# A change to a kernel

A Trainium2 kernel in Tile for eight cores. Each change is traced through the code before it is run; then its result is given, and at the end why.

## The inputs

From the reference program:

~~~python
kernel_name = 'mk_hybrid_d1_jaxref_r8_379b2b'
~~~

The reference program's inputs, by name, type and shape, before any split over the cores:

~~~text
L0_attn_a_x: bfloat16 [4, 512, 128]
L0_attn_a_Wq: bfloat16 [128, 128]
L0_attn_a_Wk: bfloat16 [128, 128]
L0_attn_a_Wv: bfloat16 [128, 128]
L0_attn_a_Wo: bfloat16 [128, 128]
L0_attn_a_bo: bfloat16 [128]
L0_attn_b_A: bfloat16 [256, 16]
L0_attn_b_Bm: bfloat16 [256, 16]
L0_attn_b_Cm: bfloat16 [16, 256]
L0_attn_b_Dv: bfloat16 [256]
L0_attn_b_W_dt: bfloat16 [256, 1]
L0_attn_b_conv_w: bfloat16 [256, 1, 3]
L0_attn_b_W_in: bfloat16 [512, 128]
L0_attn_b_W_out: bfloat16 [128, 256]
L0_ffn_Wg: bfloat16 [8, 128]
L0_ffn_bg: bfloat16 [8]
L0_ffn_bias: bfloat16 [8]
L0_ffn_W1: bfloat16 [8, 512, 128]
L0_ffn_b1: bfloat16 [8, 512]
L0_ffn_W2: bfloat16 [8, 128, 512]
L0_ffn_b2: bfloat16 [8, 128]
L0_ffn_Ws1: bfloat16 [512, 128]
L0_ffn_bs1: bfloat16 [512]
L0_ffn_Ws2: bfloat16 [128, 512]
L0_ffn_bs2: bfloat16 [128]
~~~

## The kernel

This version passes the check below.

~~~python
import ml_dtypes
import numpy as np
from concourse import bass, mybir
from concourse.kernels.custom_comms.operand import DstId, remote_transfer
from concourse.libnrt import (
    PhysicalAddress,
    get_dma_mask_from_physical,
    logical_to_physical_core_id,
)
BF = mybir.dt.bfloat16
F32 = mybir.dt.float32
AF = mybir.ActivationFunctionType
OP = mybir.AluOpType
AX = mybir.AxisListType
EPS = 1e-5
THR = 1.0
K_ID, K_NEG, K_HM, K_DM, K_N = 0, 128, 256, 272, 288
C_I0, C_I1, C_COS1, C_SIN1, C_N1 = 0, 128, 256, 768, 1280
D_COS2, D_SIN2, D_SOB, D_SPA, D_SOA, D_SPB, D_SIG, D_N2 = 0, 384, 768, 770, 772, 774, 776, 784
SLOTS = ((3, 1), (0, 1), (2, 0), (3, 2), (1, 0))
def input_shard_spec():
    return {"L0_attn_a_x": (("core_a", "core_b"), None, None)}
def build_consts():
    k = np.zeros((128, K_N), np.float32)
    k[:, K_ID : K_ID + 128] = np.eye(128)
    k[:, K_NEG : K_NEG + 128] = np.tril(np.full((128, 128), -80000.0), -1)
    for h in range(16):
        k[h * 8 : h * 8 + 8, K_HM + h] = 1
        for o in (0, 8):
            k[(64 if h < 8 else 0) + h % 8 + o, K_DM + h] = 1
    c1 = np.zeros((2, 128, C_N1), np.float32)
    c2 = np.zeros((2, 128, D_N2), np.float32)
    inv = 1.0 / 10000.0 ** (np.arange(0, 8, 2, dtype=np.float32) / 8)
    for s in range(2):
        c1[s, :, C_I0 : C_I0 + 128] = np.eye(128) * (1 - s)
        c1[s, :, C_I1 : C_I1 + 128] = np.eye(128) * s
        def table(fn, slots):
            pos = np.concatenate([SLOTS[i][s] * 128 + np.arange(128, dtype=np.float32) for i in slots])
            return fn(pos[None, :] * inv[(np.arange(128) % 8) // 2][:, None])
        c1[s, :, C_COS1 : C_COS1 + 512] = table(np.cos, (0, 1, 1, 2))
        c1[s, :, C_SIN1 : C_SIN1 + 512] = table(np.sin, (0, 1, 1, 2))
        c2[s, :, D_COS2 : D_COS2 + 384] = table(np.cos, (3, 3, 4))
        c2[s, :, D_SIN2 : D_SIN2 + 384] = table(np.sin, (3, 3, 4))
        if s == 0:
            c2[s, 0, D_SPA + 1] = 1
            c2[s, 1, D_SPB + 0] = 1
        else:
            c2[s, 1, D_SPA + 0] = 1
            c2[s, 0, D_SPB + 1] = 1
            c2[s, 0, D_SOB + 1] = 1
            c2[s, 127, D_SOA + 0] = 1
        c2[s, :, D_SIG] = s
        c2[s, :, D_SIG + 1] = 1 - s
    cv = lambda a: a.astype(ml_dtypes.bfloat16)
    return cv(k), cv(c1.reshape(256, C_N1)), cv(c2.reshape(256, D_N2))
def send_arms(tc):
    for arm in tc.SwitchCoreId([mybir.EngineType.Pool], n=512):
        rank = arm.logical % 8
        base = arm.logical - rank
        def to(r, base=base, arm=arm):
            dst = logical_to_physical_core_id(base + r, arm.node_id_4, trn_type="TRN2")
            pa = PhysicalAddress.from_phys(dst)
            src = logical_to_physical_core_id(arm.logical, arm.node_id_4, trn_type="TRN2")
            mask = get_dma_mask_from_physical(src, dst)
            return DstId(rid=pa.rid, pnc=pa.pnc), [1 << b for b in range(16) if mask >> b & 1]
        yield rank, to
def kernel(tc, ins, outs):
    nc = tc.nc
    x = ins["L0_attn_a_x"]
    out = outs[0]
    P = lambda n: ins["L0_attn_a_" + n]
    S = lambda n: ins["L0_attn_b_" + n]
    Fi = lambda n: ins["L0_ffn_" + n]
    k0, k1, k2 = build_consts()
    kc0 = nc.inline_tensor(k0, "kc0")
    kc1 = nc.inline_tensor(k1, "kc1")
    kc2 = nc.inline_tensor(k2, "kc2")
    ydr = nc.dram_tensor("ydr", [4, 512, 128], BF)
    V, A, G, T, SP = nc.vector, nc.scalar, nc.gpsimd, nc.tensor, nc.sync
    with (
        tc.manual_schedule(),
        tc.sbuf_pool(name="w", bufs=1) as wp,
        tc.sbuf_pool(name="t", bufs=2) as tp,
        tc.sbuf_pool(name="h", bufs=5) as hp,
        tc.sbuf_pool(name="p", bufs=4) as pp_,
        tc.psum_pool(name="big", bufs=2) as pbig,
        tc.psum_pool(name="sa0", bufs=1) as psa0,
        tc.psum_pool(name="sa1", bufs=1) as psa1,
        tc.psum_pool(name="sb0", bufs=1) as psb0,
        tc.psum_pool(name="sb1", bufs=1) as psb1,
    ):
        cnt = [0]
        def big():
            cnt[0] += 1
            return pbig.tile([128, 1024], F32, name=f"big{cnt[0]}", tag="big")
        turn, held = [0, 0], [False]
        def sm(j, dt=F32):
            cnt[0] += 1
            skip(j)
            k = 1 if held[0] and j == 0 else turn[j]
            return ((psa0, psa1), (psb0, psb1))[j][k].tile(
                [128, 512 if dt == F32 else 1024], dt, name=f"s{cnt[0]}", tag=f"s{j}{k}"
            )
        def skip(j):
            turn[j] = 1 - turn[j]
        def W(shape, dt, name):
            return wp.tile(shape, dt, name=name)
        def mm(o, l, r, st=True, sp=True):
            return T.matmul(o, lhsT=l, rhs=r, start=st, stop=sp, skip_group_check=True)
        xb = W([128, 4, 128], BF, "xb")
        kc = W([128, K_N], BF, "kc")
        c1 = W([128, C_N1], BF, "c1")
        c2 = W([128, D_N2], BF, "c2")
        wT = W([128, 4, 128], BF, "wT")
        W1T = W([128, 9, 512], BF, "W1T")
        W2T = W([128, 4, 9, 128], BF, "W2T")
        WinT = W([128, 512], BF, "WinT")
        w0 = W([128, 9, 512], BF, "w0")
        WoutT = W([128, 2, 128], BF, "WoutT")
        CmT = W([128, 2, 16], BF, "CmT")
        SP.dma_start(out=xb[:], in_=x[0].rearrange("(b p) d -> p b d", p=128))
        for i, n in enumerate(("Wq", "Wk", "Wv")):
            SP.dma_start_transpose(out=wT[:, i : i + 1, :], in_=P(n)[:, :])
        SP.dma_start_transpose(out=W1T[:, 8:9, :], in_=Fi("Ws1")[:, :])
        SP.dma_start_transpose(
            out=W1T[:, 0:8, :].rearrange("p e h -> p (e h)").unsqueeze(1),
            in_=Fi("W1")[:, :, :].rearrange("e h d -> (e h) d"),
        )
        SP.dma_start_transpose(out=wT[:, 3:4, :], in_=P("Wo")[:, :])
        SP.dma_start_transpose(out=W2T[:, :, 8, :], in_=Fi("Ws2")[:, :])
        for a in range(3):
            SP.dma_start(
                out=w0[:, 3 * a : 3 * a + 3, :].rearrange("p e h -> p (e h)"),
                in_=W1T[0:1, 3 * a : 3 * a + 3, :].rearrange("p e h -> p (e h)").unsqueeze(1).to_broadcast([1, 128, 1536]),
            )
        SP.dma_start_transpose(out=WinT[:].unsqueeze(1), in_=S("W_in")[:, :])
        SP.dma_start_transpose(out=WoutT[:], in_=S("W_out")[:, :])
        SP.dma_start_transpose(out=CmT[:], in_=S("Cm")[:, :])
        for e in (0, 4):
            SP.dma_start_transpose(
                out=W2T[:, :, e : e + 4, :].rearrange("p a e d -> p a (e d)"),
                in_=Fi("W2")[e : e + 4, :, :].rearrange("e d h -> (e d) h"),
            )
        s_ = A.partition_id() & 1
        A.dma_start(out=c1[:], in_=kc1[bass.ds(s_ * 128, 128), :])
        A.preload_act_table(AF.Exp)
        A.dma_start(out=c2[:], in_=kc2[bass.ds(s_ * 128, 128), :])
        G.dma_start(out=kc[:], in_=kc0[:, :])
        boB = W([128, 128], BF, "boB")
        G.dma_start(out=boB[:], in_=P("bo")[:].partition_broadcast(128))
        Wgn = W([8, 128], BF, "Wgn")
        G.dma_start(out=Wgn[:], in_=Fi("Wg")[:, :])
        gb = W([8, 2], BF, "gb")
        G.dma_start(out=gb[:, 0:1], in_=Fi("bg")[:].unsqueeze(1))
        G.dma_start(out=gb[:, 1:2], in_=Fi("bias")[:].unsqueeze(1))
        mhalf = W([128, 4], F32, "mhalf")
        V.memset(mhalf[:], -0.5)
        wz = W([128, 512], BF, "wz")
        V.memset(wz[:], 0.0)
        warm = sm(1)
        def keep_warm(n, to=None):
            for _ in range(n):
                mm((to or warm)[:, 0:512], wz[:, 0:128], wz[:])
        keep_warm(9)
        b2z = W([128, 128], BF, "b2z")
        V.memset(b2z[:], 0.0)
        CmZ = W([96, 2, 256], BF, "CmZ")
        V.memset(CmZ[:], 0.0)
        Va = W([128, 5, 16, 9], BF, "Va")
        V.memset(Va[:, 0:3, :, 8:9], 1.0)
        QA = W([128, 16, 256], BF, "QA")
        QB = W([128, 16, 128], BF, "QB")
        KL = W([128, 256], BF, "KL")
        KH = W([128, 2, 256], BF, "KH")
        V.memset(QA[64:128, 0:8, :], 0.0)
        V.memset(QB[64:128, 0:8, :], 0.0)
        G.memset(KL[64:128, :], 0.0)
        G.memset(KH[0:64, 1, :], 0.0)
        A.copy(out=QA[0:64, 8:16, :], in_=wz[0:64, 0:256].unsqueeze(1).to_broadcast([64, 8, 256]))
        gram = sm(1)
        for i in range(2):
            mm(gram[:, i * 128 : (i + 1) * 128], wT[:, i, :], wT[:, i, :])
        gsq = W([128, 256], BF, "gsq")
        A.activation(out=gsq[:], in_=gram[:, 0:256], func=AF.Square)
        A.copy(out=QB[0:64, 8:16, :], in_=wz[0:64, 0:128].unsqueeze(1).to_broadcast([64, 8, 128]))
        ST = {}
        def stats_tile(e, tag, nb):
            st = ST[tag] = W([128, nb, 9], F32, f"st{tag}")
            e.memset(st[:], 0.0)
            e.memset(st[:, :, 8:9], 128 * EPS)
        for tag in ("a0", "a1"):
            stats_tile(V, tag, 2)
        def stats(src, nb, tag, between=None):
            st = ST[tag]
            mv = tp.tile([128, nb, 2], F32, name=f"mv{tag}", tag=f"mv{nb}")
            rs = tp.tile([128, nb], F32, name=f"rs{tag}", tag=f"rs{nb}")
            for j in range(nb):
                V.bn_stats(out=st[:, j, 0:6], in_=src[:, j, :])
            if between:
                between()
            for j in range(nb):
                V.bn_aggr(out=mv[:, j, :], in_=st[:, j, :])
            G.tensor_tensor(out=rs[:], in0=mv[:, :, 1], in1=mhalf[:, 0:nb], op=OP.pow)
            return mv, rs
        def normed(dst, src, mv, rs, j):
            return V.tensor_scalar(
                out=dst, in0=src, scalar1=mv[:, j, 0:1], scalar2=rs[:, j : j + 1], op0=OP.subtract, op1=OP.mult
            )
        ident = kc[:, K_ID : K_ID + 128]
        lo = stats(xb[:, 0:2, :], 2, "a0")
        hi = stats(xb[:, 2:4, :], 2, "a1")
        HM = W([128, 16, 128], BF, "HM")
        G.tensor_copy(out=HM[:], in_=kc[:, K_HM : K_HM + 16].unsqueeze(2).to_broadcast([128, 16, 128]))
        AB = W([128, 2, 2, 16], BF, "AB")
        G.dma_start(out=AB[:, 0], in_=S("A")[:, :].rearrange("(a p) n -> p a n", p=128))
        G.dma_start(out=AB[:, 1], in_=S("Bm")[:, :].rearrange("(a p) n -> p a n", p=128))
        Wdt = W([128, 2, 2], BF, "Wdt")
        G.dma_start(out=Wdt[:, 0, :], in_=S("W_dt")[:, :].rearrange("(a p) o -> p (a o)", p=128))
        xh = W([128, 4, 128], BF, "xh")
        def norm_in(*blocks):
            for b in blocks:
                normed(xh[:, b, :], xb[:, b, :], *(lo, hi)[b // 2], b % 2)
        norm_in(0, 1)
        wR = W([128, 2, 64, 2], BF, "wR")
        wv = wT[:, 0:2, :].rearrange("p w (i two) -> p w i two", two=2)
        V.tensor_scalar(out=wR[:, :, :, 0], in0=wv[:, :, :, 1], scalar1=-1.0, scalar2=None, op0=OP.mult)
        V.tensor_copy(out=wR[:, :, :, 1], in_=wv[:, :, :, 0])
        norm_in(3, 2)
        wq, wk = wT[:, 0, :], wT[:, 1, :]
        wqr, wkr = (wR[:, i].rearrange("p i t -> p (i t)") for i in range(2))
        sg = W([128, 2], F32, "sg")
        V.tensor_copy(out=sg[:], in_=c2[:, D_SIG : D_SIG + 2])
        for i in range(2):
            V.tensor_copy(out=Va[:, 3 + i, :, 8:9], in_=sg[:, i : i + 1].unsqueeze(1).to_broadcast([128, 16, 1]))
        Fq = sm(1)
        for i in range(2):
            mm(Fq[:, i * 16 : (i + 1) * 16], gsq[:, i * 128 : (i + 1) * 128], kc[:, K_HM : K_HM + 16], i == 0, True)
        ones = W([128, 1], BF, "ones")
        V.memset(ones[:], 1.0)
        Fm = W([128, 2, 16], BF, "Fm")
        Fs = W([1, 32], F32, "Fs")
        ok = W([1, 16], F32, "ok")
        safe = W([1, 1], mybir.dt.int32, "safe")
        xs1 = big()
        xs2 = sm(0)
        for i in (1, 0, 2, 3, 4):
            o = xs1[:, i * 128 : (i + 1) * 128] if i < 3 else xs2[:, (i - 3) * 128 : (i - 2) * 128]
            b0, b1 = SLOTS[i]
            mm(o, xh[:, b0, :], c1[:, C_I0 : C_I0 + 128], True, False)
            mm(o, xh[:, b1, :], c1[:, C_I1 : C_I1 + 128], False, True)
        V.tensor_tensor(
            out=Fm[:], in0=Fq[:, 0:32].rearrange("p (i h) -> p i h", i=2),
            in1=kc[:, K_HM : K_HM + 16].unsqueeze(1).to_broadcast([128, 2, 16]), op=OP.mult,
        )
        Ft = sm(1)
        mm(Ft[0:1, 0:32], ones[:], Fm[:].rearrange("p i h -> p (i h)"))
        xT1 = W([128, 384], BF, "xT1")
        xT2 = W([128, 256], BF, "xT2")
        A.copy(out=xT1[:], in_=xs1[:, 0:384])
        V.tensor_copy(out=xT2[:], in_=xs2[:, 0:256])
        V.tensor_copy(out=Fs[:], in_=Ft[0:1, 0:32])
        V.scalar_tensor_tensor(
            out=ok[:], in0=Fs[:, 0:16], scalar=(16.0 / 70.0) ** 4, in1=Fs[:, 16:32], op0=OP.mult, op1=OP.mult
        )
        V.tensor_scalar(out=ok[:], in0=ok[:], scalar1=THR, scalar2=None, op0=OP.is_le)
        V.tensor_reduce(out=safe[:], in_=ok[:], axis=AX.X, op=OP.min)
        qk1 = W([128, 512], BF, "qk1")
        q2 = W([128, 128], BF, "q2")
        pr1, pm1, pq2 = sm(1), big(), big()
        for pp, a, b in ((pr1, wqr, wkr), (pm1, wq, wk)):
            mm(pp[:, 0:256], a, xT1[:, 0:256])
            mm(pp[:, 256:512], b, xT1[:, 128:384])
        for o, a, b in ((0, wqr, wkr), (512, wq, wk)):
            mm(pq2[:, o : o + 128], a, xT2[:, 0:128])
            mm(pq2[:, o + 128 : o + 384], b, xT2[:, 0:256])
        vp = sm(0)
        for i, xv in enumerate((xT1[:, 128:256], xT1[:, 256:384], xT2[:, 0:128], xT2[:, 128:256])):
            mm(vp[:, i * 128 : (i + 1) * 128], xv, wT[:, 2, :])
        vh = lambda i: vp[:, i * 128 : (i + 1) * 128].rearrange("p (h d) -> p h d", h=16)
        r1 = [W([128, 512], BF, f"r1{i}") for i in range(3)]
        r2 = [W([128, 384], BF, f"r2{i}") for i in range(4)]
        A.copy(out=r1[0][:], in_=pr1[:])
        V.tensor_tensor(out=r1[1][:], in0=pm1[:, 0:512], in1=c1[:, C_COS1 : C_COS1 + 512], op=OP.mult)
        safe_r = nc.values_load(
            safe[0:1, 0:1], engines=[mybir.EngineType.PE, mybir.EngineType.DVE],
            skip_runtime_bounds_check_because="only compared with zero",
        )
        V.tensor_tensor(out=r1[2][:], in0=r1[0][:], in1=c1[:, C_SIN1 : C_SIN1 + 512], op=OP.mult)
        V.tensor_tensor(out=qk1[:], in0=r1[1][:], in1=r1[2][:], op=OP.add)
        A.copy(out=r2[0][:], in_=pq2[:, 0:384])
        A.copy(out=r2[1][:], in_=pq2[:, 512:896])
        G.tensor_copy(out=KH[:, 0, :], in_=qk1[:, 256:512])
        G.dma_start(out=Wdt[:, 1, :], in_=S("Dv")[:].rearrange("(a p) -> p a", p=128))
        cwB = W([128, 256, 3], BF, "cwB")
        G.dma_start(
            out=cwB[:].rearrange("p e k -> p (e k)"),
            in_=S("conv_w")[:, :, :].rearrange("e o k -> (e o k)").partition_broadcast(128),
        )
        DvB = W([128, 256], BF, "DvB")
        G.dma_start(out=DvB[:], in_=S("Dv")[:].partition_broadcast(128))
        Winn = W([128, 2, 128], BF, "Winn")
        G.dma_start(out=Winn[:], in_=S("W_in")[256:512, :].rearrange("(a p) d -> p a d", p=128))
        def rope2():
            V.tensor_tensor(out=r2[2][:], in0=r2[0][:], in1=c2[:, D_SIN2 : D_SIN2 + 384], op=OP.mult)
            V.tensor_tensor(out=r2[3][:], in0=r2[1][:], in1=c2[:, D_COS2 : D_COS2 + 384], op=OP.mult)
            V.tensor_tensor(out=q2[:], in0=r2[2][:, 0:128], in1=r2[3][:, 0:128], op=OP.add)
            V.tensor_tensor(out=KL[0:64, :], in0=r2[2][0:64, 128:384], in1=r2[3][0:64, 128:384], op=OP.add)
            yield
            V.tensor_tensor(out=KH[64:128, 1, :], in0=r2[2][64:128, 128:384], in1=r2[3][64:128, 128:384], op=OP.add)
        def half(h0):
            return slice(0, 64) if h0 < 8 else slice(64, 128)
        def maskA(h0, n):
            r = half(h0)
            V.tensor_tensor(
                out=QA[r, h0 : h0 + n, :].rearrange("p h (b c) -> p h b c", b=2),
                in0=qk1[r, 0:256].rearrange("p (b c) -> p b c", b=2).unsqueeze(1).to_broadcast([64, n, 2, 128]),
                in1=HM[r, h0 : h0 + n, :].unsqueeze(2).to_broadcast([64, n, 2, 128]),
                op=OP.mult,
            )
        def maskB(h0, n):
            r = half(h0)
            V.tensor_tensor(
                out=QB[r, h0 : h0 + n, :], in0=q2[r, :].unsqueeze(1).to_broadcast([64, n, 128]),
                in1=HM[r, h0 : h0 + n, :], op=OP.mult,
            )
        keys = [
            [c[:, i * 128 : (i + 1) * 128] for c in cs for i in range(2)]
            for cs in ((qk1[:, 256:512], KL[:]), (KH[:, 0, :], KH[:, 1, :]))
        ]
        K_A, K_O2, K_B, K_O1 = range(4)
        neg = kc[:, K_NEG : K_NEG + 128]
        def softexp(sp, name):
            pT = pp_.tile([128, 8, 128], BF, name=name, tag="pT")
            n = 8 // len(sp)
            for i, t in enumerate(sp):
                A.activation(
                    out=pT[:, i * n : (i + 1) * n, :].rearrange("p u c -> p (u c)"), in_=t[:], func=AF.Exp, scale=0.125
                )
            return pT
        def score_tiles(i):
            return [sm(1), sm(1)] if i % 3 == 2 else [big()]
        def unit(sp, u):
            n = 8 // len(sp)
            return sp[u // n][:, u % n * 128 : (u % n + 1) * 128]
        def scoresA(g):
            sp = score_tiles(g)
            for i in range(4):
                h = 4 * g + i
                kk = keys[h // 8]
                mm(unit(sp, 2 * i), kk[K_A], QA[:, h, 128:256], True, False)
                mm(unit(sp, 2 * i), ident, neg, False, True)
                mm(unit(sp, 2 * i + 1), kk[K_O2], QA[:, h, 0:128])
            return sp
        def valuesA(g, pT):
            for i in range(4):
                h = 4 * g + i
                mm(oA[:, :, h, :], pT[:, 2 * i + 1, :], Va[:, 3:5, h, :], g == 0 and i == 0, False)
                mm(oA[:, 0, h, :], pT[:, 2 * i, :], Va[:, 0, h, :], False, True)
        keysB = (K_A, K_B, K_O1)
        def scoresB(g):
            sp = score_tiles(4 + g)
            for i in range(8):
                h, k = divmod(8 * g + i, 3)
                mm(unit(sp, i), keys[h // 8][keysB[k]], QB[:, h, :], True, k != 1)
                if k == 1:
                    mm(unit(sp, i), ident, neg, False, True)
            return sp
        def valuesB(g, pT):
            for i in range(8):
                h, k = divmod(8 * g + i, 3)
                mm(oB[:, h, :], pT[:, i, :], Va[:, k, h, :], False, k == 2)
        x1 = W([128, 2, 128], F32, "x1")
        obs = W([128, 16, 9], F32, "obs")
        WgT = W([128, 8], BF, "WgT")
        Wg2 = W([8, 128], BF, "Wg2")
        gc = W([8, 1], F32, "gc")
        def gate_weights():
            V.tensor_copy(out=gc[:], in_=Wgn[:, 0:1])
            V.tensor_scalar(out=Wg2[:], in0=Wgn[:], scalar1=gc[:], scalar2=None, op0=OP.subtract)
            V.tensor_tensor(out=Wg2[:, 0:1], in0=gb[:, 0:1], in1=gb[:, 1:2], op=OP.add)
        def gate_weights_T():
            pt = sm(0, BF)
            T.transpose(out=pt[:, 0:8], in_=Wg2[:], identity=ident[0:8, 0:8])
            V.tensor_copy(out=WgT[:], in_=pt[:, 0:8])
        A.copy(out=Va[:, 0, :, 0:8], in_=vh(0))
        for i in range(2):
            A.activation(out=Va[:, 3 + i, :, 0:8], in_=vh(1), func=AF.Copy, scale=sg[:, i : i + 1])
        A.copy(out=Va[:, 1:3, :, 0:8], in_=vp[:, 256:512].rearrange("p (b h d) -> p b h d", b=2, h=16))
        def true_max():
            MA = W([128, 256], BF, "MA")
            MB = W([128, 512], BF, "MB")
            for h in range(0, 16, 4):
                maskA(h, 4)
            for _ in rope2():
                pass
            maskB(0, 8)
            maskB(8, 8)
            pt = sm(1, BF)
            T.transpose(out=pt[:, 0:128], in_=neg, identity=ident)
            V.memset(MB[:], 0.0)
            V.tensor_copy(out=MA[:, 0:128], in_=pt[:, 0:128])
            V.tensor_copy(out=MB[:, 256:384], in_=pt[:, 0:128])
            for o, c in ((MA, 1), (MB, 0)):
                V.tensor_scalar(
                    out=o[:, 128:256], in0=sg[:, c : c + 1].to_broadcast([128, 128]), scalar1=-80000.0, scalar2=None,
                    op0=OP.mult,
                )
            bt = big()
            mx = W([128, 3, 16], F32, "mx")
            for g in range(4):
                for i in range(4):
                    o = bt[:, i * 256 : (i + 1) * 256]
                    mm(o, QA[:, 4 * g + i, 128:256], qk1[:, 256:512], True, False)
                    mm(o, ident, MA[:], False, True)
                    V.tensor_reduce(out=mx[:, 0, 4 * g + i : 4 * g + i + 1], in_=o, axis=AX.X, op=OP.max)
            for g in range(8):
                for i in range(2):
                    o = bt[:, i * 512 : (i + 1) * 512]
                    q = QB[:, 2 * g + i, :]
                    mm(o[:, 0:256], q, qk1[:, 256:512], True, False)
                    mm(o[:, 256:512], q, KL[:] if g < 4 else KH[:, 1, :], False, False)
                    mm(o, ident, MB[:], False, True)
                    V.tensor_reduce(out=mx[:, 1, 2 * g + i : 2 * g + i + 1], in_=o, axis=AX.X, op=OP.max)
            V.tensor_scalar(out=mx[:, 2, :], in0=mx[:, 0, :], scalar1=sg[:, 0:1], scalar2=None, op0=OP.mult)
            V.scalar_tensor_tensor(
                out=mx[:, 2, :], in0=mx[:, 1, :], scalar=sg[:, 1:2], in1=mx[:, 2, :], op0=OP.mult, op1=OP.add
            )
            MT = W([128, 3, 128], BF, "MT")
            V.memset(MT[:], 0.0)
            for c, h in ((64, 0), (0, 8)):
                V.tensor_scalar(out=MT[:, :, c : c + 8], in0=mx[:, :, h : h + 8], scalar1=-1.0, scalar2=None, op0=OP.mult)
                V.scalar_tensor_tensor(
                    out=MT[:, :, c + 8 : c + 16], in0=mx[:, :, h : h + 8], scalar=-1.0, in1=MT[:, :, c : c + 8],
                    op0=OP.mult, op1=OP.subtract,
                )
            pt = sm(1, BF)
            for i in range(3):
                T.transpose(out=pt[:, i * 128 : (i + 1) * 128], in_=MT[:, i, :], identity=ident)
            for r, h in ((slice(64, 80), slice(0, 8)), (slice(0, 16), slice(8, 16))):
                for i, o in enumerate((QA[:, :, 128:256], QB[:, :, :], QA[:, :, 0:128])):
                    V.tensor_tensor(
                        out=o[r, h, :], in0=pt[r, i * 128 : (i + 1) * 128].unsqueeze(1).to_broadcast([16, 8, 128]),
                        in1=kc[r, K_DM + h.start : K_DM + h.stop].unsqueeze(2).to_broadcast([16, 8, 128]), op=OP.mult,
                    )
            V.memset(qk1[64:80, 256:512], 1.0)
            V.memset(KL[64:80, :], 1.0)
            V.memset(KH[0:16, :, :], 1.0)
        with tc.If(safe_r == 0):
            true_max()
        maskA(0, 2)
        maskA(2, 2)
        sps = [scoresA(0)]
        maskA(4, 4)
        maskA(8, 4)
        maskA(12, 4)
        rope_b = rope2()
        next(rope_b)
        maskB(0, 8)
        next(rope_b, None)
        maskB(8, 8)
        skip(0)
        held[0] = True
        ov = psa0.tile([128, 512], F32, name="ov", tag="s00")
        oA = ov[:, 0:288].rearrange("p (b h d) -> p b h d", b=2, h=16)
        oB = ov[:, 288:432].rearrange("p (h d) -> p h d", h=16)
        W1p = W([128, 9, 512], BF, "W1p")
        units = [(e, t) for e in range(9) for t in range(4)]
        groups = [units[i : i + 8] for i in range(0, 36, 8)]
        xt = [[W([128, 128], BF, f"xt{f}{j}") for j in range(2)] for f in range(2)]
        wr = [[W([128, 128], BF, f"wr{f}{j}") for j in range(2)] for f in range(2)]
        def frames():
            tags = ("f00", "f01", "s0", "s1", "f10", "f11")
            st = W([128, 6, 9], F32, "stn")
            G.memset(st[:], 0.0)
            G.memset(st[:, :, 8:9], 128 * EPS)
            for i, tag in enumerate(tags):
                ST[tag] = st[:, i : i + 1, :]
            for f in range(2):
                for j in range(2):
                    G.memset(xt[f][j][:, 0:1], 1.0)
                    G.memset(wr[f][j][:], 0.0)
                    G.memset(wr[f][j][:, 8:9], 1.0)
        def post_attn(j):
            rec = tp.tile([128, 16, 1], F32, name=f"rec{j}", tag="rec")
            at = tp.tile([128, 128], BF, name=f"at{j}", tag="at")
            if j == 0:
                o = oA[:, 0]
            else:
                tot = W([128, 16, 9], F32, "tot")
                V.tensor_tensor(out=tot[:], in0=oB, in1=obs[:], op=OP.add)
                o = tot[:]
            V.reciprocal(out=rec[:], in_=o[:, :, 8:9])
            V.tensor_tensor(
                out=at[:].rearrange("p (h d) -> p h d", h=16), in0=o[:, :, 0:8], in1=rec[:].to_broadcast([128, 16, 8]),
                op=OP.mult,
            )
            if j == 0:
                V.tensor_copy(out=obs[:], in_=oA[:, 1])
            yield
            pt = sm(j, BF)
            T.transpose(out=pt[:, 0:128], in_=at[:], identity=ident)
            atT = tp.tile([128, 128], BF, name=f"atT{j}", tag="atT")
            V.tensor_copy(out=atT[:], in_=pt[:, 0:128])
            yield
            po = sm(j)
            b0, b1 = SLOTS[3 if j else 1]
            mm(po[:, 0:128], c1[:, C_I0 : C_I0 + 128], xb[:, b0, :], True, False)
            mm(po[:, 0:128], c1[:, C_I1 : C_I1 + 128], xb[:, b1, :], False, False)
            mm(po[:, 0:128], atT[:], wT[:, 3, :], False, True)
            V.tensor_tensor(out=x1[:, j, :], in0=po[:, 0:128], in1=boB[:], op=OP.add)
        class FFN:
            def __init__(self, f, j, xin, xout):
                self.f, self.j, self.xin, self.xout = f, j, xin, xout
                self.tag = f"{f}{j}"
                self.hs, self.hb, self.po = {}, {}, {}
                self.side = []
            def norm(self):
                f, j = self.f, self.j
                mv, rs = stats(self.xin[:, j : j + 1, :], 1, "f" + self.tag)
                yield
                normed(xt[f][j][:, 1:128], self.xin[:, j, 1:128], mv, rs, 0)
                yield
                pt = sm(j, BF)
                T.transpose(out=pt[:, 0:128], in_=xt[f][j][:], identity=ident)
                self.xT = W([128, 128], BF, f"xT{self.tag}")
                V.tensor_copy(out=self.xT[:], in_=pt[:, 0:128])
            def logits(self):
                j = self.j
                lg = sm(j)
                mm(lg[:, 0:8], self.xT[:], WgT[:])
                self.ls = tp.tile([128, 8], F32, name=f"ls{self.tag}", tag="ls")
                self.m8 = tp.tile([128, 8], F32, name=f"m8{self.tag}", tag="m8")
                V.tensor_copy(out=self.ls[:], in_=lg[:, 0:8])
                V.max(out=self.m8[:], in_=self.ls[:])
            def gates_a(self):
                self.th = th = tp.tile([128, 8], F32, name=f"th{self.tag}", tag="th")
                A.activation(out=th[:], in_=self.ls[:], func=AF.Tanh, scale=0.5)
            def gates_parts(self):
                f, j, th = self.f, self.j, self.th
                self.wf = W([128, 8], F32, f"wf{self.tag}")
                self.sum = W([128, 128], F32, f"acc{self.tag}")
                V.tensor_scalar(out=th[:], in0=th[:], scalar1=0.5, scalar2=0.5, op0=OP.mult, op1=OP.add)
                yield
                V.scalar_tensor_tensor(
                    out=self.wf[:], in0=self.ls[:], scalar=self.m8[:, 1:2], in1=th[:], op0=OP.is_ge, op1=OP.mult
                )
                yield
                V.tensor_copy(out=wr[f][j][:, 0:8], in_=self.wf[:])
            def gates(self):
                for _ in self.gates_parts():
                    pass
            def gates_T(self):
                f, j = self.f, self.j
                pw = sm(1 - j, BF)
                T.transpose(out=pw[:, 0:128], in_=wr[f][j][:], identity=ident)
                self.wrT = W([128, 128], BF, f"wrT{self.tag}")
                V.tensor_copy(out=self.wrT[:], in_=pw[:, 0:128])
            def up(self, g):
                self.up_mm(g)
                self.up_act(g)
            def up_mm(self, g, lo=0, hi=8):
                hb = self.hb[g] = big()
                for i, (e, t) in enumerate(groups[g]):
                    if lo <= i < hi:
                        mm(hb[:, i * 128 : (i + 1) * 128], W1p[:, e, t * 128 : (t + 1) * 128], self.xT[:])
            def up_act(self, g, lo=0, hi=8):
                hi, hb = min(hi, len(groups[g])), self.hb[g]
                if lo == 0:
                    self.ht = hp.tile([128, 8, 128], BF, name=f"h{self.tag}{g}", tag="h")
                ht = self.ht
                A.activation(
                    out=ht[:, lo:hi, :].rearrange("p i c -> p (i c)"), in_=hb[:, lo * 128 : hi * 128], func=AF.Gelu
                )
                for i in range(lo, hi):
                    self.hs[groups[g][i]] = ht[:, i, :]
            def mm(self, g, swap=False, apart=False, only=None):
                if g not in self.po:
                    po = sm(self.j ^ swap)
                    self.po[g] = [po[:, 0:128], (big() if apart else po)[:, 128:256]]
                es = [e for e, t in groups[g] if t == 3]
                for i, e in enumerate(es):
                    for t in range(4) if only in (None, i) else ():
                        mm(self.po[g][i], self.hs[e, t], W2T[:, t, e, :], t == 0 and (apart or not i), t == 3 and e != 8)
            def last(self):
                po = self.po[4][0]
                mm(po, self.wrT[:], b2z[:], False, not self.side)
                for s in self.side:
                    mm(po, ident, s[:], False, s is self.side[-1])
            def acc_side(self, g, only=None):
                po = self.po[g]
                for i, e in enumerate([e for e, t in groups[g] if t == 3]):
                    if only not in (None, i):
                        continue
                    s = W([128, 128], BF, f"sd{self.tag}{e}")
                    A.activation(
                        out=s[:], in_=po[i], func=AF.Copy, scale=self.wf[:, e : e + 1]
                    )
                    self.side.append(s)
            def acc(self, g, only=None):
                j, po = self.j, self.po[g]
                for i, e in enumerate([e for e, t in groups[g] if t == 3]):
                    if only not in (None, i):
                        continue
                    o, w = po[i], self.wf[:, e : e + 1] if e < 8 else None
                    if e == 8:
                        V.tensor_tensor(out=self.xout[:, j, :], in0=o, in1=self.sum[:], op=OP.add)
                    elif e == 1 and j == 0:
                        self.odd = W([128, 128], F32, f"odd{self.tag}")
                        V.tensor_scalar(out=self.odd[:], in0=o, scalar1=w, scalar2=None, op0=OP.mult)
                    else:
                        s = self.odd if e % 2 and j == 0 else self.sum
                        V.scalar_tensor_tensor(
                            out=s[:], in0=o, scalar=w, in1=s[:] if e else self.xin[:, j, :], op0=OP.mult, op1=OP.add
                        )
            def fold(self):
                V.tensor_tensor(out=self.sum[:], in0=self.sum[:], in1=self.odd[:], op=OP.add)
        x2 = W([128, 2, 128], F32, "x2")
        x3 = W([128, 2, 128], F32, "x3")
        x4 = W([128, 2, 128], BF, "x4")
        f1 = [FFN(0, j, x1, x2) for j in range(2)]
        f2 = [FFN(1, j, x3, x4) for j in range(2)]
        def weights1():
            for a in range(9):
                V.tensor_tensor(out=W1p[:, a, :], in0=W1T[:, a, :], in1=w0[:, a, :], op=OP.subtract)
                if a in (1, 4, 6, 7):
                    b = {1: 0, 4: 2, 6: 5, 7: 7}[a]
                    G.dma_start(
                        out=W1p[0:1, b : a + 1, :].rearrange("p e h -> p (e h)"),
                        in_=Fi("b1")[b : a + 1, :].rearrange("e h -> (e h)").unsqueeze(0),
                    )
                elif a == 8:
                    G.dma_start(out=W1p[0:1, 8, :], in_=Fi("bs1")[:].unsqueeze(0))
                yield
        def chain(*gens):
            for g in gens:
                if callable(g):
                    g()
                    yield
                else:
                    yield from g
                    yield
        Wc = W([128, 4, 256], BF, "Wc")
        WoH = W([128, 2, 128], BF, "WoH")
        wm = W([128, 1], F32, "wm")
        Wa = W([128, 128], BF, "Wa")
        Wgm = W([128, 128], BF, "Wgm")
        M1 = W([128, 128], BF, "M1")
        CmO = W([96, 128], BF, "CmO")
        CmR = W([128, 2, 96], BF, "CmR")
        zt = W([128, 2, 128], BF, "zt")
        zT = W([128, 2, 130], BF, "zT")
        stt = W([96, 2, 128], F32, "stt")
        mt = [W([96, 128], BF, f"mt{j}") for j in range(2)]
        EDG = [W([128, 128], BF, f"edg{j}") for j in range(2)]
        SPt = [W([96, 4], F32, f"spt{j}") for j in range(2)]
        su = [W([96, 128], F32, f"su{j}") for j in range(2)]
        ini = W([96, 2], F32, "ini")
        car = W([96, 1], F32, "car")
        wmR = W([128, 128], BF, "wmR")
        def weights2():
            WdR = W([128, 2, 128], BF, "WdR")
            WdB = W([128, 2, 16], BF, "WdB")
            DvW = W([128, 2, 128], BF, "DvW")
            G.tensor_copy(out=WdR[:], in_=Wdt[:, 0, :].unsqueeze(2).to_broadcast([128, 2, 128]))
            G.tensor_tensor(
                out=WdB[:], in0=AB[:, 1, :, :], in1=Wdt[:, 0, :].unsqueeze(2).to_broadcast([128, 2, 16]), op=OP.mult
            )
            yield
            G.tensor_tensor(
                out=DvW[:], in0=Winn[:], in1=Wdt[:, 1, :].unsqueeze(2).to_broadcast([128, 2, 128]), op=OP.mult
            )
            G.memset(Wa[:], 0.0)
            G.memset(Wgm[:], 0.0)
            G.memset(CmR[:], 0.0)
            G.tensor_copy(
                out=CmR[:].rearrange("p a (k n) -> p a k n", k=3)[:, :, :, 0:16],
                in_=CmT[:].unsqueeze(2).to_broadcast([128, 2, 3, 16]),
            )
            G.memset(zT[:], 0.0)
            yield
            for j in range(2):
                G.memset(EDG[j][:], 0.0)
                G.memset(SPt[j][:], 0.0)
                G.memset(su[j][:], 0.0)
            G.memset(SPt[0][0:16, 1:2], 1.0)
            G.memset(SPt[1][0:64, 0:1], 1.0)
            G.memset(car[:], 1.0)
            G.memset(ini[:], 0.0)
            for r in (32, 64):
                G.memset(ini[r : r + 16, 1:2], 1.0)
                G.tensor_copy(out=ini[r : r + 16, 0:1], in_=sg[r : r + 16, 0:1])
            yield
            V.tensor_reduce(out=wm[:], in_=WinT[:, 256:512], axis=AX.X, op=OP.add)
            V.tensor_scalar(out=wm[:], in0=wm[:], scalar1=1.0 / 256, scalar2=None, op0=OP.mult)
            yield
            pw = sm(1)
            for a in range(2):
                mm(pw[:, 0:16], WdR[:, a, :], AB[:, 0, a, :], a == 0, a == 1)
            for a in range(2):
                mm(pw[:, 16:32], Winn[:, a, :], WdB[:, a, :], False, a == 1)
            for a in range(2):
                mm(pw[:, 128:256], DvW[:, a, :], WoutT[:, a, :], False, a == 1)
            for a in range(2):
                mm(pw[0:96, 256:384], CmR[:, a, :], WoutT[:, a, :], False, a == 1)
            yield
            V.tensor_copy(out=Wgm[:, 0:16], in_=pw[:, 16:32])
            V.tensor_scalar(
                out=Wa[:, 0:96].rearrange("p (k n) -> p k n", k=3)[:, :, 0:16],
                in0=pw[:, 0:16].unsqueeze(1).to_broadcast([128, 3, 16]), scalar1=wm[:], scalar2=None, op0=OP.mult,
            )
            yield
            A.copy(out=M1[:], in_=pw[:, 128:256])
            A.copy(out=CmO[:], in_=pw[0:96, 256:384])
            yield
            G.tensor_copy(out=wmR[:], in_=wm[:].to_broadcast([128, 128]))
            for r in (32, 64):
                G.tensor_copy(out=CmZ[r : r + 16, 0, :], in_=CmZ[0:16, 0, :])
            G.tensor_scalar(out=CmZ[:, 1, :], in0=CmZ[:, 0, :], scalar1=-1.0, scalar2=None, op0=OP.mult)
            G.tensor_scalar(out=WoH[:], in0=WoutT[:], scalar1=0.5, scalar2=None, op0=OP.mult)
        def weights3():
            for k in range(3):
                G.tensor_tensor(out=Wc[:, k, :], in0=WinT[:, 0:256], in1=cwB[:, :, k], op=OP.mult)
                yield
            G.tensor_tensor(out=Wc[:, 3, :], in0=WinT[:, 256:512], in1=DvB[:], op=OP.mult)
            G.tensor_tensor(out=Wc[:, 1, :], in0=Wc[:, 1, :], in1=Wc[:, 3, :], op=OP.subtract)
        w3 = weights3()
        steps = [("A", g) for g in range(4)] + [("B", g) for g in range(6)]
        scores = lambda t: (scoresA if t[0] == "A" else scoresB)(t[1])
        side = chain(post_attn(0), f1[0].norm())
        wgen = weights1()
        SP.dma_start(out=b2z[0:8, :], in_=Fi("b2")[:, :])
        SP.dma_start(out=b2z[8:9, :], in_=Fi("bs2")[:].unsqueeze(0))
        SP.dma_start(out=CmZ[0:16, 0, :], in_=S("Cm")[:, :])
        w2 = weights2()
        vals = lambda t, p: (valuesA if t[0] == "A" else valuesB)(t[1], p)
        prev = None
        for i, (blk, g) in enumerate(steps):
            if i == 0:
                sps.append(scores(steps[1]))
            pT = softexp(sps[i], f"pT{i}")
            if prev:
                vals(*prev)
            if i in (4, 5):
                next(side)
            if i + 2 < len(steps):
                sps.append(scores(steps[i + 2]))
            if i == 5:
                next(side)
            if i == 1:
                frames()
            if i == 3:
                gate_weights()
            prev = ((blk, g), pT)
            if i == 6:
                next(side)
            for _ in range({3: 2, 4: 2, 5: 1, 6: 2}.get(i, 0)):
                next(wgen, None)
            if i in (2, 4):
                next(w2, None)
            if i == 8:
                gate_weights_T()
                keep_warm(3, sm(0))
            if i == 9:
                next(side)
                for _ in wgen:
                    pass
                next(w2)
                for _ in side:
                    pass
                a_ = f1[0]
        held[0] = False
        A.preload_act_table(AF.Gelu)
        vals(*prev)
        a_.up(0)
        zc = [zT[:, j, 1:129] for j in range(2)]
        def ssm_pre(j, ap=None, between=None):
            mv, rs = stats(x2[:, j : j + 1, :], 1, f"s{j}", between)
            yield
            normed(zt[:, j, :], x2[:, j, :], mv, rs, 0)
            yield
            pt = sm(j, BF)
            T.transpose(out=pt[:, 0:128], in_=zt[:, j, :], identity=ident)
            V.tensor_copy(out=zc[j], in_=pt[:, 0:128])
            yield
            ap = (ap or sm)(j)
            mm(ap[:, 0:128], Wa[:], zc[j])
            mm(ap[:, 128:256], wmR[:], zc[j])
            mm(ap[:, 256:384], Wgm[:], zc[j])
            dts = tp.tile([16, 128], F32, name=f"dts{j}", tag="dts")
            A.copy(out=dts[:], in_=ap[0:16, 128:256])
            yield
            V.tensor_tensor(out=su[j][0:16, :], in0=ap[0:16, 256:384], in1=dts[:], op=OP.mult)
            yield
            V.tensor_tensor_scan(
                out=stt[:, j, :], data0=ap[0:96, 0:128], data1=su[j][:], initial=ini[:, j : j + 1], op0=OP.mult, op1=OP.add
            )
        def exchange(cc, j):
            for rank, to in send_arms(tc):
                d, e = to(rank ^ 1)
                me, f = to(rank)
                par = rank & 1
                sem = cc.sems[j].sem
                tr = [
                    remote_transfer(dst_ids=[d], dma_engine_mask=e[i], remote_sem=sem, src=src, dst=dst)
                    for i, (src, dst) in enumerate(
                        [(zt[0:1, j, :], EDG[j][0:1, :]), (zt[127:128, j, :], EDG[j][1:2, :])]
                    )
                ]
                so = 2 * par if j == 0 else 1 - par
                for i, t in enumerate((d, me)[: 2 - j]):
                    m = [q for q in (e, f)[i] if q > e[1]][4 * i : 4 * i + 4]
                    for k, r in enumerate((32, 0)):
                        c = so + k * (1 - j)
                        o = 64 if j and k else 32
                        tr.append(
                            remote_transfer(
                                dst_ids=[t], dma_engine_mask=sum(m[2 * k : 2 * k + 2]), remote_sem=sem,
                                src=stt[r : r + 16, j, 127:128], dst=SPt[j][o : o + 16, c : c + 1],
                            )
                        )
                cc.remote_dma_fused(tr)
            cc.wait_inc(cc.sems[j], 10 - 4 * j, acquire=[EDG[j][:], SPt[j][:]])
        def carries():
            V.tensor_scalar(out=mt[0][:], in0=stt[:, 0, :], scalar1=SPt[0][:, 1:2], scalar2=None, op0=OP.mult)
            yield
            c = [SPt[0][32:48, k : k + 1] for k in range(4)]
            V.scalar_tensor_tensor(out=car[32:48, :], in0=c[1], scalar=c[2], in1=c[3], op0=OP.mult, op1=OP.add)
            yield
            V.tensor_scalar(
                out=mt[1][:], in0=stt[:, 1, :], scalar1=car[:], scalar2=SPt[1][:, 0:1], op0=OP.mult, op1=OP.mult
            )
        def ssm_main(j, D):
            y = sm(0)[:, 0:256]
            for e in range(2):
                es = slice(e * 128, (e + 1) * 128)
                mm(y[:, es], Wc[:, 3, es], zc[j], e == 0, False)
                mm(D[:, es], Wc[:, 0, es], zT[:, j, 0:128], e == 0, False)
                mm(D[:, es], Wc[:, 1, es], zc[j], False, False)
                mm(D[:, es], Wc[:, 2, es], zT[:, j, 2:130], False, False)
            return y
        def ssm_states(j, k, t):
            for e in range(2):
                es = slice(e * 128, (e + 1) * 128)
                mm(t[:, es], CmZ[:, k, es], mt[j][:], False, not k)
        def ssm_post(j, y, D):
            po = sm(j)
            hp_, o = po[:, 128:130], po[:, 0:128]
            def halos():
                so, sp_ = (D_SOB, D_SPA) if j == 0 else (D_SOA, D_SPB)
                mm(hp_, zt[:, 1 - j, :], c2[:, so : so + 2], False, False)
                mm(hp_, EDG[j][:], c2[:, sp_ : sp_ + 2], False, True)
            def copy():
                hl = tp.tile([128, 2], BF, name=f"hl{j}", tag="hl")
                V.tensor_copy(out=hl[:], in_=hp_)
                return hl
            mm(o, zc[j], ident, True, False)
            mm(o, zc[j], M1[:], False, False)
            if j:
                yield
                halos()
                hl = copy()
            ssm_states(j, 0, y)
            th = tp.tile([128, 256], F32, name=f"tg{j}", tag="tg")
            A.activation(out=th[:], in_=y, func=AF.Tanh, scale=0.5)
            t = tp.tile([128, 256], BF, name=f"tz{j}", tag="tz")
            if j:
                yield
            ssm_states(j, 1, D)
            yield
            if not j:
                mm(o, mt[0][:], CmO[:], False, False)
                halos()
                hl = copy()
                yield
            for e in range(2):
                es = slice(e * 128, (e + 1) * 128)
                mm(D[:, e * 128 : e * 128 + 1], Wc[:, 0, es], hl[:, 0:1], False, False)
                mm(D[:, e * 128 + 127 : e * 128 + 128], Wc[:, 2, es], hl[:, 1:2], False, e == 1)
            V.scalar_tensor_tensor(out=t[:], in0=th[:], scalar=1.0, in1=D, op0=OP.add, op1=OP.mult)
            yield
            if j:
                mm(o, mt[1][:], CmO[:], False, False)
            yield
            for e in range(2):
                mm(o, t[:, e * 128 : (e + 1) * 128], WoH[:, e, :], False, e == 1)
            V.tensor_tensor(out=x3[:, j, :], in0=o, in1=x2[:, j, :], op=OP.add)
        def run(gen):
            for _ in gen:
                pass
        a_, b_ = f1
        side = chain(post_attn(1), f1[1].norm())
        next(side)
        next(w3)
        a_.up(1)
        next(side)
        a_.logits()
        next(side)
        a_.gates_a()
        next(side)
        next(w2)
        SP.dma_start(
            out=ydr[:, :, :].rearrange("b (p c) d -> p b (c d)", p=128),
            in_=W1p[:, 8, :].unsqueeze(1).to_broadcast([128, 4, 512]),
        )
        next(w2)
        next(w2)
        a_.up(2)
        next(side)
        a_.gates()
        a_.up(3)
        next(w2)
        a_.mm(0)
        next(side)
        a_.acc(0, 0)
        a_.up(4)
        a_.mm(1)
        a_.acc(0, 1)
        b_.up(0)
        a_.mm(2, True)
        a_.acc(1)
        b_.logits()
        a_.acc(2)
        b_.up_mm(1)
        b_.gates_a()
        b_.up_act(1)
        skip(1)
        a_.gates_T()
        a_.mm(3)
        a_.mm(4)
        a_.last()
        b_.up(2)
        bg = b_.gates_parts()
        a_.acc(3)
        next(bg)
        a_.fold()
        next(bg)
        a_.acc(4)
        run(bg)
        run(w3)
        run(w2)
        shared = [EDG[0][:], EDG[1][:], SPt[0][:], SPt[1][:], ydr[:, :, :]]
        with tc.collective(replica_groups=[list(range(8))], shared_outs=shared, sems=4) as cc:
            wide = []
            def wide_ap(j):
                wide.append(big())
                return wide[0]
            side = ssm_pre(0, wide_ap)
            next(side)
            b_.up(3)
            b_.mm(0)
            b_.acc(0)
            b_.up(4)
            b_.mm(1)
            next(side)
            b_.gates_T()
            b_.acc(1, 0)
            b_.mm(2, True, only=0)
            next(side)
            b_.acc(1, 1)
            b_.mm(2, only=1)
            b_.acc_side(2)
            b_.mm(3, apart=True, only=0)
            next(side)
            b_.mm(3, only=1)
            b_.acc(3, 0)
            b_.acc(3, 1)
            next(side)
            b_.mm(4)
            b_.last()
            b_.acc(4)
            run(side)
            exchange(cc, 0)
            sB = ssm_pre(1)
            next(sB)
            wb = big()
            DA = wb[:, 512:768]
            yA = ssm_main(0, DA)
            keep_warm(4, wb)
            cg = carries()
            next(cg)
            post = ssm_post(0, yA, DA)
            next(post)
            next(sB)
            next(cg)
            next(post)
            next(sB)
            next(post)
            next(sB)
            next(post)
            next(sB)
            run(post)
            n0 = f2[0].norm()
            next(n0)
            run(sB)
            exchange(cc, 1)
            next(n0)
            a_, b_ = f2
            DB = sm(1)[:, 0:256]
            yB = ssm_main(1, DB)
            keep_warm(3, big())
            post = ssm_post(1, yB, DB)
            next(post)
            run(cg)
            run(n0)
            next(post)
            a_.up_mm(0)
            next(post)
            def send(j):
                for rank, to in send_arms(tc):
                    d, e = to(0)
                    b, s = divmod(rank, 2)
                    blk = 3 - s if j else s
                    cc.remote_dma_fused(
                        [
                            remote_transfer(
                                dst_ids=[d], dma_engine_mask=sum(e[:8]), remote_sem=cc.sems[2 + j].sem,
                                src=x4[:, j, :], dst=ydr[b, blk * 128 : blk * 128 + 128, :],
                            )
                        ]
                    )
                    if rank == 0:
                        cc.wait_inc(cc.sems[2 + j], 64, acquire=[ydr[:, :, :]])
                SP.dma_start(out=out[:, j * 256 : j * 256 + 256, :], in_=ydr[:, j * 256 : j * 256 + 256, :])
            next(post)
            a_.up_act(0)
            a_.up(1)
            next(post)
            run(post)
            a_.logits()
            n1 = b_.norm()
            next(n1)
            a_.gates_a()
            a_.up(2)
            a_.gates()
            a_.mm(0)
            a_.up(3)
            next(n1)
            a_.mm(1)
            run(n1)
            a_.up(4)
            a_.mm(2, True, only=0)
            b_.up(0)
            a_.mm(2, only=1)
            a_.acc(0)
            a_.acc(1)
            b_.logits()
            b_.up_mm(1)
            b_.up_act(1)
            b_.gates_a()
            a_.mm(3)
            a_.acc(2)
            skip(1)
            a_.gates_T()
            b_.up(2)
            a_.mm(4)
            a_.last()
            bg = b_.gates_parts()
            a_.acc(3)
            next(bg)
            a_.fold()
            next(bg)
            a_.acc(4)
            send(0)
            run(bg)
            b_.up(3)
            b_.mm(0)
            b_.acc(0)
            b_.up(4)
            b_.gates_T()
            b_.mm(1)
            b_.acc_side(1)
            b_.mm(2, True)
            b_.acc_side(2)
            b_.mm(3, apart=True)
            b_.acc(3)
            b_.mm(4, True)
            b_.last()
            b_.acc(4)
            send(1)
~~~

## The check

Each version is built for the chip and then run in the instruction-level simulator with its race detector on. The run must end, and the outputs must be finite and agree with the reference within bounds. A version can fail by a data race, a semaphore race, a deadlock, NaN or inf, wrong values, a read of memory that it has not written, or a refusal by the build. The simulator fills memory that was never written with NaN and refuses most reads of bytes that still belong to an earlier tile. Tile gives a tile its slot at its first write; tiles of one tag take their slots in the order in which the code first writes them, while other ready work may be reordered; a deadlock over slots is found when the kernel is built.

## Change 1, to the kernel above

~~~diff
--- before.py
+++ after.py
@@ -370,7 +370,7 @@
                 h, k = divmod(8 * g + i, 3)
                 mm(oB[:, h, :], pT[:, i, :], Va[:, k, h, :], False, k == 2)
         x1 = W([128, 2, 128], F32, "x1")
-        obs = W([128, 16, 9], F32, "obs")
+        obs = W([128, 2, 16, 9], F32, "obs")
         WgT = W([128, 8], BF, "WgT")
         Wg2 = W([8, 128], BF, "Wg2")
         gc = W([8, 1], F32, "gc")
@@ -484,18 +484,17 @@
             rec = tp.tile([128, 16, 1], F32, name=f"rec{j}", tag="rec")
             at = tp.tile([128, 128], BF, name=f"at{j}", tag="at")
             if j == 0:
-                o = oA[:, 0]
+                V.tensor_copy(out=obs[:], in_=oA)
+                o = obs[:, 0]
             else:
                 tot = W([128, 16, 9], F32, "tot")
-                V.tensor_tensor(out=tot[:], in0=oB, in1=obs[:], op=OP.add)
+                V.tensor_tensor(out=tot[:], in0=oB, in1=obs[:, 1], op=OP.add)
                 o = tot[:]
             V.reciprocal(out=rec[:], in_=o[:, :, 8:9])
             V.tensor_tensor(
                 out=at[:].rearrange("p (h d) -> p h d", h=16), in0=o[:, :, 0:8], in1=rec[:].to_broadcast([128, 16, 8]),
                 op=OP.mult,
             )
-            if j == 0:
-                V.tensor_copy(out=obs[:], in_=oA[:, 1])
             yield
             pt = sm(j, BF)
             T.transpose(out=pt[:, 0:128], in_=at[:], identity=ident)
@@ -742,6 +741,9 @@
                 vals(*prev)
             if i in (4, 5):
                 next(side)
+            if i == 5:
+                next(wgen)
+                next(wgen)
             if i + 2 < len(steps):
                 sps.append(scores(steps[i + 2]))
             if i == 5:
@@ -753,13 +755,12 @@
             prev = ((blk, g), pT)
             if i == 6:
                 next(side)
-            for _ in range({3: 2, 4: 2, 5: 1, 6: 2}.get(i, 0)):
+            for _ in range({3: 2, 4: 1, 6: 2}.get(i, 0)):
                 next(wgen, None)
             if i in (2, 4):
                 next(w2, None)
             if i == 8:
-                gate_weights_T()
-                keep_warm(3, sm(0))
+                keep_warm(2, sm(0))
             if i == 9:
                 next(side)
                 for _ in wgen:
@@ -768,9 +769,10 @@
                 for _ in side:
                     pass
                 a_ = f1[0]
-        held[0] = False
         A.preload_act_table(AF.Gelu)
         vals(*prev)
+        gate_weights_T()
+        held[0] = False
         a_.up(0)
         zc = [zT[:, j, 1:129] for j in range(2)]
         def ssm_pre(j, ap=None, between=None):
~~~

### Trace

1. Hunks in diff order.
 - `obs` grows from `[128, 16, 9]` to `[128, 2, 16, 9]` F32.
 - `post_attn(0)` first copies all of `oA` (PSUM, tag `s00`, columns 0 to 287) into `obs`, and takes `o = obs[:, 0]`. `post_attn(1)` adds `obs[:, 1]`. The later copy of `oA[:, 1]` goes.
 - At trip 5, two `next(wgen)` come before the scores.
 - The per-trip table becomes `{3: 2, 4: 1, 6: 2}`.
 - At trip 8, `gate_weights_T()` is gone and `keep_warm` drops from 3 to 2 (tag `s01`).
 - After the loop, `gate_weights_T()` follows `vals(*prev)`, and `held[0] = False` moves below it.

2. Size and shape of `obs`. It now takes 2·16·9·4 = 1152 bytes per partition, up from 576. The large constants (`W1T`, `w0`, `W1p` and `W2T` at 9216 each, `QA` at 8192) leave the pool far from 208 KiB, so 576 bytes need no sum. The source is `ov[:, 0:288].rearrange("p (b h d) -> p b h d", b=2, h=16)`, an access pattern of shape [128, 2, 16, 9], equal to `obs[:]`. It has three free dimensions, as the operands of `maskA` already do. VectorE may read fp32 PSUM and write SBUF.

3. Are the values in `oA` final when the copy runs? Steps 0 to 3 are A and 4 to 9 are B. At trip 4, `prev` is A group 3, so `vals(*prev)` issues the last `valuesA` matmuls (heads 12 to 15), and only then `if i in (4, 5): next(side)` runs the copy. `valuesB` group 0 is issued at trip 5 into `oB`, columns 288 to 431. Both halves of `oA` are therefore complete, and the matrix-to-vector dependency on `ov` is traced by Tile.

4. PE writes to `oB` share the bank with the VectorE copy. Can they collide? The page on PSUM in the Trainium skill says a write and a read of one bank and quadrant by two engines raise an error, so ordering is needed. Both go through the single tile `ov`, and Tile serializes two engines on the same bank of a tensor. The new code has one PSUM read in place of three, with the two later VectorE operations now on SBUF. The window shrinks.

5. Are readers of `obs` after its writer? `V.reciprocal` reads `obs[:, 0][:, :, 8:9]` and the multiply reads `[:, :, 0:8]`. The DRAIN on VectorE does not make a read-after-write safe, as the Trainium skill's VectorE page warns, so a semaphore is required. These are ordinary tile accesses outside any critical section, so Tile emits it. Shapes: `o` is [128, 16, 9] and `rec` is [128, 16, 1], as before. The index is right: slot 0 is the j=0 output, while slot 1 holds the partial sum that `post_attn(1)` adds to `oB`, exactly what the old single-slot copy held. That addition has one PSUM input and one SBUF input, which is legal.

6. `weights1` trips. Old counts were 2, 2, 1, 2 at trips 3 to 6; new ones are 2, 1, 2, 2. Both reach 7 by the end of trip 6. New assignment: trip 3 does a=0,1; trip 4 a=2; trip 5 a=3,4; trip 6 a=5,6; trip 9 finishes a=7,8. The bare `next` at trip 5 cannot raise StopIteration with nine yields. The DMA at a=4 covers `b=2..4`, whose three subtractions precede it. The first reader of `W1p` is `a_.up(0)`, after all of this.

7. Could the two VectorE subtractions at trip 5 block something into a cycle? They sit between the `atT` copy and the `x1` addition. They read `W1T` and `w0`, produced by DMAs queued before the loop, and take no PSUM slot. PE scores for step 7 use `score_tiles(7)`, 7 % 3 = 1, hence a `big` tile freed by the exponentials on ScalarE. Nothing on VectorE waits for a later instruction. Timing shifts only.

8. Slots of tag `s01`. While `held[0]` is true, `sm(0)` always yields k=1. Old order from trip 8: gate transpose, warm tile, norm transpose (trip 9). New order: warm tile, norm transpose, gate transpose. With one buffer each tile waits for the release of the one before. The warm tile is released by its own two matmuls. The norm tile is released by the copy into `xT`, which is queued on VectorE at trip 9. The gate transpose then runs on PE after `vals(*prev)`, and its copy into `WgT` follows on VectorE. No earlier entry in either queue waits on a later one.

9. Would moving the release of `held` let something take `s00` while `ov` is live? The moved call runs with `held[0]` still true, so it gets `s01`, not the bank holding `oB`. This matters because a bf16 transpose clears the bank's bits and overwrites, and `ov` is read later by `post_attn(1)`. The line `held[0] = False` comes after the call, which settles it.

10. Does the parity of `turn[0]` change later banks? Each version calls `sm(0)` for one gate transpose and one warm tile before `held` drops, so the toggle count is equal. The first unheld `sm(0)` is in `a_.logits()`. Before that, `next(side)` has issued `tot = oB + obs[:, 1]`, the last access to `ov`, so either bank can be released.

11. `WgT`: who writes it before its first read? `gate_weights()` at trip 3 fills `Wg2`, and `gate_weights_T()` writes `WgT` before `a_.up(0)`. The first reader is `mm(lg[:, 0:8], self.xT[:], WgT[:])` in `a_.logits()`, after `a_.up(1)`. The write precedes it in program order and the dependency is traced. The removed warm matmul wrote zeros that nobody reads.

12. Weighing. No suspicion led to a failure. The riskiest new access is the gate transpose placed while `ov` is still unread; it is closed by `k = 1 if held[0] and j == 0 else turn[j]` together with the position of `held[0] = False`. The next riskiest is the wide copy from `oA`, closed by `vals(*prev)` preceding `next(side)` at trip 4. Arithmetic is unchanged, and the forecast is that the version passes.

Verdict before the run: it passes the check (chance of passing: 94 in 100).

### Result

The version passed the check.

## Why change 1 passed

A near version deadlocked:

~~~text
concourse.bass_interp.DeadlockException: Deadlock detected!
Tile s31_840 (needed by I-841, InstMatmult from kernel.py::383) is waiting for a slot of tag 's00' of pool 'sa0' (bufs=1); all of that tag's slots are held by ov_502.
If the tiles on a line above must be live at the same time, raise bufs= for their tag or give some of them another tag.
Core 0, ins I-842, InstTensorCopy from kernel.py::384 deadlocked waiting for instruction I-841, InstMatmult from kernel.py::383 to complete in instruction I-842
Core 0, ins I-844, InstMatmult from kernel.py::109 deadlocked waiting for instruction I-841, InstMatmult from kernel.py::383 to start in instruction I-844
[cut]
~~~

From that version to this one:

~~~diff
--- before.py
+++ after.py
@@ -770,8 +770,8 @@
                     pass
                 a_ = f1[0]
-        held[0] = False
         A.preload_act_table(AF.Gelu)
         vals(*prev)
         gate_weights_T()
+        held[0] = False
         a_.up(0)
         zc = [zT[:, j, 1:129] for j in range(2)]
~~~

The weakest place is the gate transpose, issued after `vals(*prev)` while `ov` still holds the only `s00` slot. `post_attn(1)` reads `ov` later, through `in0=oB`. The line that keeps this right is `k = 1 if held[0] and j == 0 else turn[j]`: with `held[0] = False` placed after `gate_weights_T()`, the call gets `s01`.

In the near version the release comes first, so `turn[0]` chooses. It toggles at `xs2`, `vp`, the bare `skip(0)`, twice in `post_attn(0)`, once in the norm and once at the warm tile. That leaves 1, and the gate call makes it 0, which is `s00`. The message says exactly this: `s31_840` waits for tag `s00`, "held by ov_502".

The copy I-842 waits for I-841. The release of `ov` needs the `tot` addition, which comes after that copy in VectorE order, so likely this closes the cycle. The blocked I-844 is likely an `up(0)` matmul behind the transpose.

The rule comes from the message: with `bufs=1`, a tile waits until the holder of its tag's slot is released. In the passing version `ov` has its last read issued before the first unheld `sm(0)`, in `a_.logits()`.

On a chip. No chip run of this version is shown, and a pass in the simulator leaves that open.

The trace in hindsight. Step 9 decided it, backed by steps 8 and 10: the gate call still runs held and gets `s01`, and `tot` precedes the first unheld `sm(0)`.

Step 9 is false on the consequence: "This matters because a bf16 transpose clears the bank's bits and overwrites". The fact about the transpose stands, but Tile does not hand over a slot that `ov` holds; the near run shows a wait on `s00` that ends in deadlock, with nothing overwritten. Step 12's "while `ov` is still unread" holds only for the `oB` columns, since `oA` was copied out at trip 4.

The recounts hold: 7 `wgen` trips by trip 6 in both versions, 1152 against 576 bytes, one PSUM read for three. The pass settles, in the simulator, the wide `oA` copy, the moved subtractions and the tile order on `s01`.

To carry over. When a tile allocation is moved past a flag that steers it away from a live single-buffer tag, recount the alternation to find which tag it gets, and check whether the holder's last reader is queued behind the new tile's own consumer.
